# A change to a kernel

A Trainium2 kernel in raw Bass. Each change is traced through the code before it is run; then its result is given, and at the end why.

## The inputs

The reference program's inputs, by name, type and shape:

~~~text
x: float32 [16, 100, 128]
ctx_1024: float32 [16, 1444, 128]
mask_BxSxS2_ik0: int32 [16, 100, 1444]
mask_Bx1x1xS2_ik0: int32 [16, 1, 1, 1444]
L0_xattn_W: float32 [128, 128]
L0_xattn_b: float32 [128]
L0_ffn_routers: float32 [4, 128, 16]
L0_ffn_W1: float32 [16, 128, 512]
L0_ffn_W2: float32 [16, 512, 128]
L1_xattn_wq: float32 [128, 128]
L1_xattn_bq: float32 [128]
L1_xattn_wk: float32 [128, 128]
L1_xattn_bk: float32 [128]
L1_xattn_wv: float32 [128, 128]
L1_xattn_bv: float32 [128]
L1_xattn_wo: float32 [128, 128]
L1_xattn_bo: float32 [128]
L1_ffn_W_r: float32 [128, 128]
L1_ffn_W_k: float32 [128, 128]
L1_ffn_W_v: float32 [128, 128]
L1_ffn_mu_r: float32 [128]
L1_ffn_mu_k: float32 [128]
L2_xattn_wq: float32 [128, 128]
L2_xattn_bq: float32 [128]
L2_xattn_wk: float32 [128, 128]
L2_xattn_bk: float32 [128]
L2_xattn_wv: float32 [128, 128]
L2_xattn_bv: float32 [128]
L2_xattn_wo: float32 [128, 128]
L2_xattn_bo: float32 [128]
L2_ffn_router_w: float32 [128, 64]
L2_ffn_router_b: float32 [64]
L2_ffn_w1: float32 [64, 128, 32]
L2_ffn_b1: float32 [64, 32]
L2_ffn_w2: float32 [64, 32, 128]
L2_ffn_b2: float32 [64, 128]
L2_ffn_sw1: float32 [2, 128, 256]
L2_ffn_sb1: float32 [2, 256]
L2_ffn_sw2: float32 [2, 256, 128]
L2_ffn_sb2: float32 [2, 128]
L3_xattn_Wq: float32 [128, 128]
L3_xattn_bq: float32 [128]
L3_xattn_Wkv: float32 [128, 256]
L3_xattn_bkv: float32 [256]
L3_xattn_Wproj: float32 [128, 128]
L3_xattn_bproj: float32 [128]
L3_xattn_gq: float32 [8]
L3_xattn_gk: float32 [8]
L3_ffn_Wg: float32 [128, 8]
L3_ffn_W1: float32 [8, 128, 512]
L3_ffn_b1: float32 [8, 512]
L3_ffn_W2: float32 [8, 512, 128]
L3_ffn_b2: float32 [8, 128]
~~~

## The kernel

This version passes the check below. Parts that the changes do not touch are left out, as marked.

~~~python
from contextlib import ExitStack
import concourse.bass as bass
from concourse import mybir
F32 = mybir.dt.float32
F32R = mybir.dt.float32r
I32 = mybir.dt.int32
U32 = mybir.dt.uint32
ALU = mybir.AluOpType
ACT = mybir.ActivationFunctionType
X = mybir.AxisListType.X
B, SQ, D = 16, 100, 128
SK = 1444
NT = B * SQ
KT = (SK + 127) // 128
KLAST = SK - 128 * (KT - 1)
H, HD = 16, 8
GH = 4
GROUPS = H // GH
GQ = GH * SQ
TG = 4
BG = B // TG
NTG = NT // TG
E0, FF, L0 = 16, 512, 4
FC = FF // 128
# ... lines 25 to 28 left out
E2, H2, K2 = 64, 32, 8
HC2 = E2 * H2 // 128
ES, HS2 = 2, 256
SC2 = ES * HS2 // 128
# ... lines 33 to 46 left out
    def done(self, ins):
        ins.then_inc(self.sem, 1)
        self.n += 1
        self.eng.wait_ge(self.sem, self.base + self.n)
# ... lines 51 to 62 left out
    def sb(self, name, shape, dtype=F32):
        return self.stack.enter_context(self.nc.sbuf_tensor(f"{self.tag}_{name}", shape, dtype))
    def ps(self, name, shape):
        return self.stack.enter_context(self.nc.psum_tensor(f"{self.tag}_{name}", shape, F32))
# ... lines 67 to 69 left out
    def sems(self, names):
        return [self.sem(n) for n in names.split()]
    def block(self):
        return self.stack.enter_context(self.nc.Block())
def setup(nc, k, ins):
    with Scope(nc, "setup") as c:
        x_in, filled, cut, made = c.sems("x_in filled cut made")
        block = c.block()
        @block.sync
        def _(sp):
            sp.dma_start(k.x[:, :, :], ins["x"].rearrange("b q d -> q b d")).then_inc(x_in, 16)
            sp.wait_ge(x_in, 16)
# ... lines 82 to 113 left out
        def _(dve):
            dve.wait_ge(made, 1)
            ch = Chain(dve, made)
            ch.n = 1
            ch.done(dve.tensor_reduce(k.groupmask[:, :], k.headmask[:, :].rearrange("p (g j) -> p j g", j=GH), X, ALU.add))
            ch.done(dve.tensor_reduce(k.first[:, :], k.inhead[:, :, :], X, ALU.add))
            ch.done(dve.tensor_scalar(k.negident[:, :], k.ident[0:H, 0:H], -1.0, None, ALU.mult))
def layernorm(nc, k, tag, rows_to=None, loads=None, fills=None):
    with Scope(nc, tag) as c:
        centred = c.sb("centred", [SQ, B, D])
        square = c.sb("square", [SQ, B, D]) if rows_to is None else rows_to
        total, mean, spread, var, std, inv = (c.sb(n, [SQ, B]) for n in "total mean spread var std inv".split())
        turned = c.ps("turned", [128, TG, 512])
        step, centred_ready, squared, var_ready, std_ready, xn_ready, turned_ready, copied = c.sems(
            "step centred squared var std xn turned copied")
        halves = [slice(h * B // 2, (h + 1) * B // 2) for h in range(2)]
        block = c.block()
        if loads is not None:
            @block.sync
            def _(sp):
                loads(sp)
        if fills is not None:
            @block.gpsimd
            def _(pool):
                fills(pool)
# ... lines 139 to 158 left out
        def _(pe):
            for g in range(TG):
                pe.wait_ge(xn_ready, g + 1)
                for j in range(BG):
                    last = pe.transpose(turned[:, g, j * SQ:(j + 1) * SQ], square[:, g * BG + j, :], k.ident[0:SQ, 0:SQ])
                last.then_inc(turned_ready, 1)
        @block.scalar
        def _(act):
            act.preload_act_table(ACT.Sqrt)
            for h, s in enumerate(halves):
                act.wait_ge(centred_ready, h + 1)
                act.activation(square[:, s, :], centred[:, s, :], ACT.Square).then_inc(squared, 1)
            for h, s in enumerate(halves):
                act.wait_ge(var_ready, h + 1)
                act.activation(std[:, s], var[:, s], ACT.Sqrt).then_inc(std_ready, 1)
            for g in range(TG):
                act.wait_ge(turned_ready, g + 1)
                act.copy(k.xnT[:, g * NTG:(g + 1) * NTG], turned[:, g, 0:NTG]).then_inc(copied, 1)
def l0_attention(nc, k, m, ins):
    with Scope(nc, "l0a") as c:
        w = c.sb("w", [128, D])
        bias = c.sb("b", [128, 1])
        (w_in,) = c.sems("w_in")
        def loads(sp):
# ... lines 183 to 191 left out
        logits = c.sb("logits", [SQ, 2, SK])
        probs = c.sb("probs", [SQ, 2, SK])
        probsT = c.sb("probsT", [128, 2, KT, SQ])
        negmax = c.sb("negmax", [SQ, 2])
        total = c.sb("total", [SQ, 2])
        inv = c.sb("inv", [SQ, 2])
        ps = c.ps("ps", [128, 2, 3 * 512])
        py = c.ps("py", [128, 2, 512])
# ... lines 200 to 204 left out
        q1_ready, scored, masked, maxed, exped, turned, kept, outed, added, step = c.sems(
            "q1_ready scored masked maxed exped turned kept outed added step")
        block = c.block()
# ... lines 208 to 350 left out
PAIRS = 2
PC = 2 * (HD + 1)
VC = GROUPS * PAIRS * PC
UNITS = KT * GROUPS
SPAN = 3
SLOTS = UNITS // SPAN
NP = 6
# ... lines 358 to 362 left out
class KeyMaker:
    ROUND = B // L0
    KU = 12
    HALF = KT // 2
    RING = 4
    def __init__(self, nc, o, store, ins):
        self.store, self.ins = store, ins
# ... lines 370 to 379 left out
        self.w_in, self.filled = o.sems("kw_in filled")
# ... lines 381 to 387 left out
    def loads(self, sp):
# ... lines 389 to 407 left out
    def values_act(self, act, b, t, bank):
# ... lines 409 to 412 left out
        at = (t % self.HALF) * VC
        act.copy(self.vst[:, half % 2, :, at:at + VC].rearrange("p n (h e) -> p n h e", e=HD + 1)[:, :, :, 0:HD],
                 bank[:, 0:3 * D].rearrange("p (n h e) -> p n h e", n=3, e=HD)).then_inc(self.v_kept, 1)
    def values_sp(self, sp, b):
        for part in range(2):
            half = 2 * b + part
            sp.wait_ge(self.v_kept, b * KT + (part + 1) * self.HALF)
            at = part * self.HALF * VC
# ... lines 421 to 447 left out
    def keys_act(self, act, b, banks):
# ... lines 449 to 454 left out
        def keep(layer, ci, x):
# ... lines 456 to 459 left out
            act.activation(self.made[:, self.place(b, layer), a:a + m], banks[self.BANK[x]][:, 0:m], ACT.Identity,
                           bias=self.cols[:, layer - 1:layer]).then_inc(self.k_kept, 1)
# ... lines 462 to 513 left out
    def keys_sp(self, sp, b):
        def out(layer):
# ... lines 516 to 519 left out
            at = self.place(b, layer)
# ... lines 521 to 529 left out
def heads_attention(nc, k, ins, layer, store):
    masked, normed = layer == 2, layer == 3
    with Scope(nc, f"a{layer}") as c:
# ... lines 533 to 541 left out
        w_in, wo_in, cols_in, cleared, stack_made = c.sems("w_in wo_in cols_in cleared stack_made")
# ... lines 543 to 555 left out
        def loads(sp):
# ... lines 557 to 571 left out
        def fills(pool):
# ... lines 573 to 576 left out
            for h in range(H):
                g, p, j = h // GH, h % GH // 2, h % 2
                at = 32 * g + (HD + 1) * j
# ... lines 580 to 590 left out
        probs = c.sb("probs", [128, NP, SPAN * GQ])
# ... lines 592 to 594 left out
        own = c.sb("own", [128, PAIRS, SQ])
# ... lines 596 to 622 left out
        bias_full, prod_ready, bound_full, flag_ready, parted = c.sems("bias_full prod_ready bound_full flag_ready parted")
        scored, exped, mixed, qstack_ready = c.sems("scored exped mixed qstack_ready")
        numer_free, own_ready, den_full, att_ready, y_full, added = c.sems(
            "numer_free own_ready den_full att_ready y_full added")
        counted, v_kept = c.sems("counted v_kept")
        max_full, max_free, turned, shift_ready, row_ready = c.sems("max_full max_free turned shift_ready row_ready")
        d_step, f_step, a_step, m_step = c.sems("d_step f_step a_step m_step")
        block = c.block()
# ... lines 631 to 633 left out
        def _(sp):
            for b in range(1, B):
                for half in range(2):
                    sp.wait_ge(k_low, 2 * b - 1 + half)
                    load_keys(sp, b, half)
                if b >= 2:
                    sp.wait_ge(mixed, (b - 1) * KT)
                    load_values(sp, b)
        @block.tensor
        def _(pe):
# ... lines 644 to 656 left out
            for n in range(TG * GROUPS):
                at, g = divmod(n, GROUPS)
# ... lines 659 to 664 left out
                to = score[:, (n % 6) * 512:(n % 6) * 512 + NTG]
# ... lines 666 to 691 left out
            def maxima(b):
# ... lines 693 to 698 left out
                for h in range(H):
                    pe.wait_ge(max_free, b * H + h + 1)
                    g = h // GH
                    for a, m in KCHUNKS:
                        at = (h % 2) * 1536 + a
# ... lines 704 to 713 left out
            def scores(b, s, shifted):
# ... lines 715 to 717 left out
                for i in range(SPAN):
                    t, g = divmod(s * SPAN + i, GROUPS)
                    to = slot_ps[:, n % 2, i, 0:GQ]
# ... lines 721 to 771 left out
        def _(act):
# ... lines 773 to 792 left out
            for n in range(0, TG * GROUPS, 2):
                at, g = divmod(n, GROUPS)
# ... lines 795 to 807 left out
        def _(dve):
# ... lines 809 to 853 left out
            for n in range(1, TG * GROUPS, 2):
                at, g = divmod(n, GROUPS)
                dve.wait_ge(stacked, n + 1)
                dve.tensor_copy(qrep[:, g, at * BG:(at + 1) * BG, :],
                                score[:, (n % 6) * 512:(n % 6) * 512 + NTG].rearrange("p (b q) -> p b q", q=SQ)).then_inc(rep_dve, 1)
            for half in range(2):
                dve.wait_ge(k_high, half + 1)
                low = kstack[64:128, 0, half * KHALF:(half + 1) * KHALF]
                dve.tensor_tensor(low, kraw[64:128, half, :], low.bitcast(F32), ALU.subtract).then_inc(k_low, 1)
# ... lines 863 to 872 left out
            def low_keys(b, half):
                dve.wait_ge(k_high, 2 * b + half + 1)
                low = kstack[64:128, b % 2, half * KHALF:(half + 1) * KHALF]
                dve.tensor_tensor(low, kraw[64:128, half, :], low.bitcast(F32), ALU.subtract).then_inc(k_low, 1)
# ... lines 877 to 887 left out
            def mask_values(b):
                dve.wait_ge(v_in[b % 2], 16 * (b // 2) + 16)
                dve.tensor_tensor(v[:, b % 2, :, :], v[:, b % 2, :, :],
                                  keep[:, b, :].unsqueeze(2).to_broadcast([128, KT, VC]), ALU.mult).then_inc(v_kept, 1)
            def maxima(b):
                if b:
                    dve.wait_ge(scored, b * SLOTS)
                if masked:
                    dve.tensor_copy(batchrow[:, :], k.ident[0:B, b:b + 1].to_broadcast([B, GQ])).then_inc(row_ready, 1)
# ... lines 897 to 900 left out
                dve.wait_ge(turned, b + 1)
                dve.tensor_tensor(shift[:, :, :], misc[0:H, 0:SQ].unsqueeze(1).to_broadcast([H, H, SQ]),
                                  k.negident[:, :].unsqueeze(2).to_broadcast([H, H, SQ]), ALU.mult).then_inc(shift_ready, 1)
            def batches(shifted):
# ... lines 905 to 917 left out
                if shifted:
                    dve.sem_inc(max_free, 2)
                dve.wait_ge(bias_full, 1)
                fin.done(dve.tensor_tensor(bo[:, :], bo[:, :], misc[0:SQ, 0:D], ALU.add))
                fin.done(dve.tensor_tensor(k.x[:, :, :], k.x[:, :, :], bo[:, :].unsqueeze(1).to_broadcast([SQ, B, D]), ALU.add))
                dve.sem_inc(biased, 1)
                for b in range(B + 1):
# ... lines 925 to 928 left out
                    if b:
                        dve.wait_ge(mixed, b * KT)
                        fin.done(dve.tensor_scalar(own[:, :, :], numer_[:, :, 0, :], k.first[:, 0:1], None, ALU.mult))
                        dve.scalar_tensor_tensor(own[:, :, :], numer_[:, :, 1, :], k.first[:, 1:2], own[:, :, :],
                                                 ALU.mult, ALU.add).then_inc(own_ready, 1)
                        dve.wait_ge(own_ready, b)
                        dve.sem_inc(numer_free, 1)
                    if b + 1 < B:
                        high_keys(b + 1, 0)
                    if b:
                        dve.wait_ge(den_full, b)
                        fin.done(dve.reciprocal(rden[:, :, :], misc[:, 0:PAIRS * SQ].rearrange("r (p q) -> r p q", p=PAIRS)))
                        dve.tensor_tensor(att[:, :, :], own[:, :, :], rden[:, :, :], ALU.mult).then_inc(att_ready, 1)
# ... lines 942 to 944 left out
                    if b:
                        dve.wait_ge(y_full, b)
                        dve.tensor_tensor(k.x[:, b - 1, :], k.x[:, b - 1, :], misc[0:SQ, 256:256 + D], ALU.add).then_inc(added, 1)
# ... lines 948 to 951 left out
                dve.wait_ge(added, B)
            dve.wait_ge(numer_free, 1)
            dve.wait_ge(flag_ready, 1)
            dve.sem_inc(parted, 1)
# ... lines 956 to 960 left out
def softmax_rows(dve, act_done, ch, logits, top, e, total, inv, probs, exp_ready, exped, E):
    wide = lambda a: a.unsqueeze(2).to_broadcast([SQ, B, E])
    ch.done(dve.tensor_reduce(top[:, :], logits[:, :, :], X, ALU.max))
    dve.tensor_tensor(e[:, :, :], logits[:, :, :], wide(top[:, :]), ALU.subtract).then_inc(exp_ready, 1)
    dve.wait_ge(exped, act_done)
    ch.done(dve.tensor_reduce(total[:, :], e[:, :, :], X, ALU.add))
    ch.done(dve.reciprocal(inv[:, :], total[:, :]))
    ch.done(dve.tensor_tensor(probs[:, :, :], e[:, :, :], wide(inv[:, :]), ALU.mult))
def first_largest(dve, ch, k, values, top, hit, onehot, E):
    wide = lambda a: a.unsqueeze(2).to_broadcast([SQ, B, E])
    back = k.backwards[0:SQ, 0:E].unsqueeze(1).to_broadcast([SQ, B, E])
    ch.done(dve.tensor_reduce(top[:, :], values[:, :, :], X, ALU.max))
    ch.done(dve.tensor_tensor(hit[:, :, :], values[:, :, :], wide(top[:, :]), ALU.is_equal))
    ch.done(dve.tensor_tensor(hit[:, :, :], hit[:, :, :], back, ALU.mult))
    best = k.best
    ch.done(dve.tensor_reduce(best[:, :], hit[:, :, :], X, ALU.max))
    ch.done(dve.tensor_tensor(onehot[:, :, :], wide(best[:, :]), back, ALU.is_equal))
def l1_ffn(nc, k, ins):
    with Scope(nc, "f1") as c:
        w = c.sb("w", [128, 3, D])
        mu = c.sb("mu", [128, 4])
        (w_in,) = c.sems("w_in")
        def loads(sp):
            for n, name in enumerate(("W_rT", "W_kT", "W_vT")):
                sp.dma_start(w[:, n, :], ins[name]).then_inc(w_in, 16)
            sp.dma_start(mu[:, 0:1], ins["mu_r"]).then_inc(w_in, 16)
            sp.dma_start(mu[:, 1:2], ins["mu_k"]).then_inc(w_in, 16)
        layernorm(nc, k, "ln1f", loads=loads)
        xr = c.sb("xr", [128, B, SQ])
        xk = c.sb("xk", [128, B, SQ])
        act_k = c.sb("act_k", [128, NT])
        sq_k = c.sb("sq_k", [128, NT])
        gate = c.sb("gate", [SQ, B, D])
        part = c.sb("part", [SQ, B, D])
        ps = c.ps("ps", [128, TG, 512])
        pv = c.ps("pv", [128, TG, 512])
        k_full, relued, squared, r_full, gated, v_full, step = c.sems(
            "k_full relued squared r_full gated v_full step")
        block = c.block()
        @block.vector
        def _(dve):
            ch = Chain(dve, step)
            xn = k.xnT[:, :].rearrange("p (b q) -> p b q", q=SQ)
            dve.wait_ge(w_in, 80)
            ch.done(dve.tensor_scalar(mu[:, 2:4], mu[:, 0:2], -1.0, 1.0, ALU.mult, ALU.add))
            for n, t in ((1, xk), (0, xr)):
                ch.done(dve.tensor_scalar(t[:, :, :], xn, mu[:, n:n + 1], None, ALU.mult))
                ch.done(dve.scalar_tensor_tensor(t[:, :, 1:SQ], xn[:, :, 0:SQ - 1], mu[:, 2 + n:3 + n],
                                                 t[:, :, 1:SQ], ALU.mult, ALU.add))
            for g in range(TG):
                dve.wait_ge(relued, g + 1)
                dve.tensor_tensor(sq_k[:, g * NTG:(g + 1) * NTG], act_k[:, g * NTG:(g + 1) * NTG],
                                  act_k[:, g * NTG:(g + 1) * NTG], ALU.mult).then_inc(squared, 1)
            for g in range(TG):
                dve.wait_ge(v_full, g + 1)
                dve.wait_ge(gated, g + 1)
                s = slice(g * BG, (g + 1) * BG)
                ch.done(dve.tensor_tensor(part[:, s, :], gate[:, s, :],
                                          pv[0:SQ, g, :].rearrange("q (b d) -> q b d", d=D), ALU.mult))
                ch.done(dve.tensor_tensor(k.x[:, s, :], k.x[:, s, :], part[:, s, :], ALU.add))
        @block.tensor
        def _(pe):
            pe.wait_ge(step, 3)
            for g in range(TG):
                pe.matmul(ps[:, g, 0:NTG], w[:, 1, :], xk[:, g * BG:(g + 1) * BG, :],
                          start=True, stop=True).then_inc(k_full, 1)
            pe.wait_ge(step, 5)
            for g in range(TG):
                pe.wait_ge(relued, g + 1)
                for j in range(BG):
                    last = pe.matmul(ps[0:SQ, g, j * D:(j + 1) * D], xr[:, g * BG + j, :], w[:, 0, :],
                                     start=True, stop=True)
                last.then_inc(r_full, 1)
            for g in range(TG):
                pe.wait_ge(squared, g + 1)
                for j in range(BG):
                    b = g * BG + j
                    last = pe.matmul(pv[0:SQ, g, j * D:(j + 1) * D], sq_k[:, b * SQ:(b + 1) * SQ], w[:, 2, :],
                                     start=True, stop=True)
                last.then_inc(v_full, 1)
        @block.scalar
        def _(act):
            for g in range(TG):
                act.wait_ge(k_full, g + 1)
                act.activation(act_k[:, g * NTG:(g + 1) * NTG], ps[:, g, 0:NTG], ACT.Relu).then_inc(relued, 1)
            for g in range(TG):
                act.wait_ge(r_full, g + 1)
# ... lines 1048 to 1209 stand in the diff
        self.w2 = o.sb("w2", [128, 2, FC, D])
        self.b1 = o.sb("b1", [128, 2, FC])
        self.loaded = o.sems("w_in0 w_in1")
        self.ins = ins
    def load(self, sp, e, j):
        ins = self.ins
        sp.dma_start(self.w1[:, j, :], ins["L3_W1"][e]).then_inc(self.loaded[j], 16)
        sp.dma_start(self.w2[:, j, :, :], ins["L3_W2"][e].rearrange("(c p) d -> p c d", p=128)).then_inc(self.loaded[j], 16)
        sp.dma_start(self.b1[:, j, :], ins["L3_b1"][e]).then_inc(self.loaded[j], 16)
def all_experts(nc, k, experts, E, func, gates, acc):
    with Scope(nc, "f3d") as c:
        w1, w2, b1, w_in = experts.w1, experts.w2, experts.b1, experts.loaded
        own = c.sb("own", [SQ, 2, B])
        hidden = c.sb("hidden", [128, 2, FC, NTG])
        ph = c.ps("ph", [128, 4, 512])
        py = c.ps("py", [128, 2, 512])
        h_full, h_ready, y_full, y_added, own_ready, step = c.sems(
            "h_full h_ready y_full y_added own_ready step")
        block = c.block()
        HALVES = E // 2
        @block.sync
        def _(sp):
            with sp.Fori(1, HALVES) as i:
                for j in range(2):
                    sp.wait_ge(y_full, TG * (2 * i + j) - TG + 2)
                    experts.load(sp, 2 * i + j, j)
        W_IN = 48
        @block.tensor
        def _(pe):
            def up(e, i, j, g):
                s = TG * e + g
                if g == 0:
                    pe.wait_ge(w_in[j], W_IN * i + W_IN)
                for ci in range(FC):
                    pe.wait_ge(h_ready, FC * s + ci + 1)
                    pe.matmul(ph[:, ci, 0:NTG], w1[:, j, ci * 128:(ci + 1) * 128], k.xnT[:, g * NTG:(g + 1) * NTG],
                              start=True, stop=True).then_inc(h_full, 1)
            def down(e, j, g, prev=0):
                s = TG * e + g - prev
                pe.wait_ge(h_ready, FC * s + 2 * FC)
                pe.wait_ge(y_added, s + 1)
                gg = (g - prev) % TG
                for jb in range(BG):
                    for ci in range(FC):
                        last = pe.matmul(py[0:SQ, gg % 2, jb * D:(jb + 1) * D], hidden[:, gg % 2, ci, jb * SQ:(jb + 1) * SQ],
                                         w2[:, j, ci, :], start=(ci == 0), stop=(ci == FC - 1))
                last.then_inc(y_full, 1)
            up(0, 0, 0, 0)
            for g in range(1, TG):
                up(0, 0, 0, g)
                down(0, 0, g, 1)
            up(1, 0, 1, 0)
            down(1, 0, 0, 1)
            for g in range(1, TG):
                up(1, 0, 1, g)
                down(1, 1, g, 1)
            with pe.Fori(1, HALVES) as i:
                for j in range(2):
                    for g in range(TG):
                        up(2 * i + j, i, j, g)
                        down(2 * i + j, j if g else 1 - j, g, 1)
            down(E, 1, 0, 1)
        @block.scalar
        def _(act):
            act.sem_inc(h_ready, FC)
            act.preload_act_table(func)
            def ups(e, i, j):
                act.wait_ge(w_in[j], W_IN * i + W_IN)
                for g in range(TG):
                    s = TG * e + g
                    act.wait_ge(y_full, s + 1)
                    for ci in range(FC):
                        act.wait_ge(h_full, FC * s + ci + 1)
                        act.activation(hidden[:, g % 2, ci, :], ph[:, ci, 0:NTG], func,
                                       bias=b1[:, j, ci:ci + 1]).then_inc(h_ready, 1)
            act.sem_inc(y_full, 2)
            with act.Fori(0, HALVES) as i:
# ... lines 1287 to 1289 left out
        def _(dve):
            dve.sem_inc(y_added, 2)
            def adds(e, j):
                dve.tensor_copy(own[:, j, :], gates[:, :, e]).then_inc(own_ready, 1)
                dve.wait_ge(own_ready, e + 1)
                for g in range(TG):
                    s = TG * e + g
                    dve.wait_ge(y_full, s + 3)
                    for jb in range(BG):
                        b = g * BG + jb
                        dve.scalar_tensor_tensor(acc[:, b, :], py[0:SQ, g % 2, jb * D:(jb + 1) * D], own[:, j, b:b + 1],
                                                 acc[:, b, :], ALU.mult, ALU.add).then_inc(step, 1)
                    dve.wait_ge(step, s * BG + BG)
                    dve.sem_inc(y_added, 1)
            with dve.Fori(0, HALVES) as i:
                adds(2 * i, 0)
                adds(2 * i + 1, 1)
def l0_round(nc, k, m, maker, ins, layer):
    rows_, router = m.rows, m.router
    with Scope(nc, f"f0r{layer}") as c:
# ... lines 1310 to 1315 left out
        earlier = c.sb("earlier", [SQ, E0, E0])
        first, end = c.sb("first", [SQ, E0]), c.sb("end", [SQ, E0])
# ... lines 1318 to 1322 left out
        top, best, total, gate = (c.sb(n, [SQ, B]) for n in "top best total gate".split())
# ... lines 1324 to 1326 left out
        w1 = c.sb("w1", [128, 2, FF])
        hidden = c.sb("hidden", [128, 2, FC, 128])
        ph = c.ps("ph", [128, 2, 512])
        py = c.ps("py", [128, 2, 512])
        pt = c.ps("pt", [128, 2, 512])
        pr = c.ps("pr", [128, 2, 512])
        (routed, exp_ready, exped, scanned, counted, slot_ready, expert_ready, sorted_, turned, xsT_ready,
# ... lines 1334 to 1337 left out
        block = c.block()
        xs_in = c.sems(" ".join(f"xs_in{i}" for i in range(BLOCKS // GB)))
        fetched = c.sems(" ".join(f"fetched{g}" for g in range(TG)))
        more = layer < L0 - 1
# ... lines 1342 to 1358 left out
        def choose(ch, dve, s, scores):
            n = s.stop - s.start
            wide = lambda a: a.unsqueeze(2).to_broadcast([SQ, n, E0])
            back = k.backwards[0:SQ, 0:E0].unsqueeze(1).to_broadcast([SQ, n, E0])
            ch.done(dve.tensor_reduce(top[:, s], scores, X, ALU.max))
            ch.done(dve.tensor_tensor(hit[:, s, :], scores, wide(top[:, s]), ALU.is_equal))
            ch.done(dve.tensor_tensor(hit[:, s, :], hit[:, s, :], back, ALU.mult))
            ch.done(dve.tensor_reduce(best[:, s], hit[:, s, :], X, ALU.max))
            ch.done(dve.tensor_tensor(m.onehot[:, :, s].rearrange("q e b -> q b e"), wide(best[:, s]), back, ALU.is_equal))
            ch.done(dve.tensor_tensor(m.shifted[:, s, :], scores, wide(top[:, s]), ALU.subtract))
        @block.sync
        def _(sp):
            if layer == 0:
                for e in range(E0):
                    sp.dma_start(m.w1[:, e, :], ins["L0_W1"][e]).then_inc(m.up_in, 16)
# ... lines 1374 to 1385 left out
        def _(pool):
            if layer == 0:
                for e in range(E0):
                    pool.dma_start(m.w2[:, e, :, :], ins["L0_W2"][e].rearrange("(c p) d -> p c d", p=128)).then_inc(m.weights_in, 16)
            pool.wait_ge(slot_ready, 1)
            if layer == 0:
                pool.wait_ge(m.cleared, 16 * -(-BLOCKS * 128 // NT))
# ... lines 1393 to 1409 left out
        def _(pe):
# ... lines 1411 to 1459 left out
            def up(s, j):
                pe.wait_ge(w1_ready, s + 1)
                pe.wait_ge(silued, s + 1)
                pe.wait_ge(xsT_ready, s // GB + 1)
                for ci in range(FC):
                    last = pe.matmul(ph[:, j, ci * 128:(ci + 1) * 128], w1[:, j, ci * 128:(ci + 1) * 128],
                                     xsT[:, s // GB % 2, s % GB, :], start=True, stop=True)
                last.then_inc(up_full, 1)
            def down(s, j):
                pe.wait_ge(silued, s + 1 + C)
                pe.wait_ge(ys_ready, s + 1)
                pe.sem_inc(parted, 1)
                ex = pe.value_load(expert[0:1, s:s + 1] if isinstance(s, int) else expert[0:1, bass.ds(s, 1)],
                                   min_val=0, max_val=E0 - 1)
                for ci in range(FC):
                    last = pe.matmul(py[:, j, 0:D], hidden[:, j, ci, :], m.w2[:, bass.ds(ex, 1), ci, :],
                                     start=(ci == 0), stop=(ci == FC - 1))
                last.then_inc(down_full, 1)
            def group(i, head, tail):
                for n in range(GB):
                    s = i * GB + n
                    up(s, n % 2)
                    if not (head and n == 0):
                        down(s - 1, (n - 1) % 2)
                    if s < len(late) * KT:
                        values_between(s)
                    if n == 1 and not tail:
                        turn(i + 1)
                if tail:
                    down(BLOCKS - 1, (BLOCKS - 1) % 2)
            def turn(i):
                pe.wait_ge(xs_in[i], 16)
                if i >= 2:
                    pe.wait_ge(xsT_ready, i - 1)
                for n in range(GB):
                    last = pe.transpose(pt[:, i % 2, n * 128:(n + 1) * 128], xs[:, i * GB + n, :], k.ident[:, :])
                last.then_inc(turned, 1)
# ... lines 1497 to 1511 left out
            def route(g):
                pe.wait_ge(copied, g + 1)
                routes(pe, g, pt[:, g % 2, :], NTG)
# ... lines 1515 to 1523 left out
        def _(act):
# ... lines 1525 to 1538 left out
            def group(i, head, tail):
                for n in range(GB):
                    s = i * GB + n
                    act.wait_ge(up_full, s + 2)
                    act.wait_ge(down_full, s + 1)
                    act.activation(hidden[:, n % 2, :, :], ph[:, n % 2, :].rearrange("p (c q) -> p c q", q=128),
                                   ACT.Silu).then_inc(silued, 1)
                    if s < len(late) * KT:
                        maker.values_act(act, late[s // KT], s % KT, spare[s % 2])
# ... lines 1548 to 1559 left out
        def _(dve):
# ... lines 1561 to 1594 left out
            def weigh(s, j):
                ex = dve.value_load(expert[0:1, s:s + 1] if isinstance(s, int) else expert[0:1, bass.ds(s, 1)],
                                    min_val=0, max_val=E0 - 1)
                dve.tensor_copy(w1[:, j, :], m.w1[:, bass.ds(ex, 1), :]).then_inc(w1_ready, 1)
# ... lines 1599 to 1603 left out
            def group(i, head, tail):
# ... lines 1605 to 1626 left out
            def scale(g):
                s = slice(g * BG, (g + 1) * BG)
                dve.wait_ge(fetched[g], 16 * BG)
                by = gate[:, s].unsqueeze(2).to_broadcast([SQ, BG, D])
                dve.tensor_tensor(rows_[:, s, :], rows_[:, s, :], by, ALU.mult).then_inc(scaled, 1)
                if not more:
                    dve.wait_ge(scaled, g + 1)
                    ch.done(dve.tensor_tensor(k.x[:, s, :], k.x[:, s, :], rows_[:, s, :], ALU.add))
            maker.keys_dve(dve, late[0], banks)
            def pick(g):
                dve.wait_ge(routed_next, g + 1)
                choose(ch, dve, slice(g * BG, (g + 1) * BG),
                       pt[0:SQ, g % 2, NTG:NTG + BG * E0].rearrange("q (b e) -> q b e", e=E0))
                dve.sem_inc(picked, 1)
# ... lines 1641 to 1658 left out
        self.w1 = o.sb("w1", [128, E0, FF])
        self.w2 = o.sb("w2", [128, E0, FC, D])
        self.rows = o.sb("rows", [SQ, B, D])
        self.router = o.sb("router", [128, L0, E0])
# ... lines 1663 to 1671 left out
def l3_ffn(nc, k, ins):
    with Scope(nc, "f3") as o:
        gates = o.sb("gates", [SQ, B, E3])
        experts = Experts(o, ins)
        with Scope(nc, "f3r") as c:
            wg = c.sb("wg", [128, E3])
            b2 = c.sb("b2", [E3, D])
            (r_in,) = c.sems("r_in")
            def loads(sp):
# ... lines 1681 to 1685 left out
            logits, e, probs, hit, one1, one2, rest, pos, before, keep, left = (
# ... lines 1687 to 1689 left out
            top, total, inv, g1, g2, den = (c.sb(n, [SQ, B]) for n in "top total inv g1 g2 den".split())
            gatesT = c.sb("gatesT", [E3, NT])
            ps = c.ps("ps", [128, 512])
            pc = c.ps("pc", [128, 512])
            pt = c.ps("pt", [128, TG, 512])
            routed, exp_ready, exped, ones_ready, counted, gated, turned, turned_in, b2_full, step = c.sems(
# ... lines 1696 to 1721 left out
            def _(act):
                act.preload_act_table(ACT.Exp)
                act.wait_ge(exp_ready, 1)
                act.activation(e[:, :, :], e[:, :, :], ACT.Exp).then_inc(exped, 1)
                act.wait_ge(turned, 1)
                act.copy(gatesT[:, :].rearrange("e (g t) -> e g t", g=TG), pt[0:E3, :, 0:NTG]).then_inc(turned_in, 1)
            @block.vector
            def _(dve):
                ch = Chain(dve, step)
                wide = lambda a: a.unsqueeze(2).to_broadcast([SQ, B, E3])
# ... lines 1732 to 1774 left out
        block = c.block()
        @block.sync
        def _(sp):
            sp.dma_start(out.rearrange("b q d -> q b d"), k.x[:, :, :]).then_inc(stored, 16)
            sp.wait_ge(stored, 16)
# ... lines 1780 to 1785 left out
        k.xnT = c.sb("xnT", [128, NT])
        k.ident = c.sb("ident", [128, 128])
# ... lines 1788 to 1792 left out
        k.ones = c.sb("ones", [128, 128])
# ... lines 1794 to 1797 left out
        k.first = c.sb("first", [128, 2])
# ... lines 1799 to 1836 left out
    for n, (q, kk, v, o, turn) in {
        1: ("L1_xattn_wq", "L1_xattn_wk", "L1_xattn_wv", "L1_xattn_wo", False),
        2: ("L2_xattn_wq", "L2_xattn_wk", "L2_xattn_wv", "L2_xattn_wo", True),
    }.items():
# ... lines 1841 to 1858 left out
    ins = {n: nc.dram_tensor(f"in_{n}", a.shape, mybir.dt.from_np(a.dtype), kind="ExternalInput").ap()
           for n, a in arrays.items()}
# ... lines 1861 to 1864 left out
~~~

## The check

Each version is built for the chip and then run in the instruction-level simulator with its race detector on. The run must end, and the outputs must be finite and agree with the reference within bounds. A version can fail by a data race, a semaphore race, a deadlock, NaN or inf, wrong values, a read of memory that it has not written, or a refusal by the build. The simulator fills memory that was never written with NaN and refuses most reads of bytes that still belong to an earlier tile.

## Change 1, to the kernel above

~~~diff
--- before.py
+++ after.py
@@ -1048,162 +1048,243 @@
                 act.activation(gate[:, g * BG:(g + 1) * BG, :], ps[0:SQ, g, :].rearrange("q (b d) -> q b d", d=D),
                                ACT.Sigmoid).then_inc(gated, 1)
 def l2_ffn(nc, k, ins):
+    CH = HC2 + SC2
+    ORDER = tuple(range(HC2, CH)) + tuple(range(HC2))
     with Scope(nc, "f2") as c:
         router = c.sb("router", [128, E2])
         router_b = c.sb("router_b", [SQ, E2])
-        w1 = c.sb("w1", [128, (HC2 + SC2) * 128])
-        b1 = c.sb("b1", [128, HC2 + SC2])
-        w2 = c.sb("w2", [128, HC2 + SC2, D])
+        w1 = c.sb("w1", [128, CH * 128])
+        b1 = c.sb("b1", [128, CH])
+        w2 = c.sb("w2", [128, CH, D])
         b2 = c.sb("b2", [2 * E2, D])
         picked = c.sb("picked", [E2, HC2, 128])
         picker = c.sb("picker", [2 * E2, HC2, 128], F32R)
         sb2 = c.sb("sb2", [ES, D])
-        (w_in,) = c.sems("w_in")
+        w_in, r_in, cut, picker_in = c.sems("w_in r_in cut picker_in")
         def loads(sp):
-            for t, name in ((router[:, :], "router_w"), (w1[:, 0:HC2 * 128], "w1"), (w1[:, HC2 * 128:], "sw1"),
+            sp.dma_start(router[:, :], ins["router_w"]).then_inc(r_in, 16)
+            sp.dma_start(router_b[:, :], ins["router_b"].partition_broadcast(SQ)).then_inc(r_in, 16)
+            for t, name in ((w1[:, 0:HC2 * 128], "w1"), (w1[:, HC2 * 128:], "sw1"),
                             (b1[:, 0:HC2], "b1"), (b1[:, HC2:], "sb1"), (w2[:, 0:HC2, :], "w2"),
                             (w2[:, HC2:, :], "sw2"), (b2[:, :], "b2"), (sb2[:, :], "sb2")):
                 sp.dma_start(t, ins[name]).then_inc(w_in, 16)
-            sp.dma_start(router_b[:, :], ins["router_b"].partition_broadcast(SQ)).then_inc(w_in, 16)
-        layernorm(nc, k, "ln2f", loads=loads)
-        logits, e, probs, left, chosen = (c.sb(n, [SQ, B, E2]) for n in "logits e probs left chosen".split())
-        weights = c.sb("weights", [SQ, B, 2, E2])
-        top, total, inv = (c.sb(n, [SQ, B]) for n in "top total inv".split())
-        best8 = c.sb("best8", [SQ, B, K2])
-        weightsT = c.sb("weightsT", [2 * E2, NT])
-        own = c.sb("own", [2 * E2, BG, SQ], F32R)
-        hidden = c.sb("hidden", [128, HC2 + SC2, NTG])
-        ph = c.ps("ph", [128, 3, 512])
-        pw = c.ps("pw", [128, 3, 512])
-        py = c.ps("py", [128, 2, 512])
-        (routed, exp_ready, exped, top_done, weighted, turned, weightsT_ready, own_ready,
-         h_full, h_free, w_full, h_ready, scaled, y_full, y_added, step, cut, picker_in) = c.sems(
-            "routed exp_ready exped top_done weighted turned weightsT own_ready h_full h_free w_full "
-            "h_ready scaled y_full y_added step cut picker_in")
-        block = c.block()
-        CH = HC2 + SC2
-        @block.sync
-        def _(sp):
-            sp.wait_ge(cut, 3)
-            for part in range(2):
-                sp.dma_start(picker[part * E2:(part + 1) * E2, :, :].bitcast(F32), picked[:, :, :]).then_inc(picker_in, 16)
-        @block.gpsimd
-        def _(pool):
+        def fills(pool):
             band = picked[:, :, :].rearrange("e c (j f) -> e (c j) f", f=H2)
             pool.memset(picked[:, :, :], 1.0).then_inc(cut, 1)
             for n, sign in enumerate((-1, 1)):
                 pool.wait_ge(cut, n + 1)
                 pool.affine_select(out=band, in_=band, pattern=[[sign, E2], [0, H2]], base=0, channel_multiplier=-sign,
                                    compare_op=ALU.is_ge, fill=0.0).then_inc(cut, 1)
+            pool.wait_ge(cut, 3)
+            for part in range(2):
+                pool.dma_start(picker[part * E2:(part + 1) * E2, :, :].bitcast(F32), picked[:, :, :]).then_inc(picker_in, 16)
+        layernorm(nc, k, "ln2f", loads=loads, fills=fills)
+        e = c.sb("e", [SQ, B, E2])
+        probs, left, chosen = (c.sb(n, [SQ, BG, E2]) for n in "probs left chosen".split())
+        weights = c.sb("weights", [SQ, BG, 2, E2])
+        top, total, inv = (c.sb(n, [SQ, BG]) for n in "top total inv".split())
+        best8 = c.sb("best8", [SQ, BG, K2])
+        own = c.sb("own", [2 * E2, 2, BG, SQ], F32R)
+        hidden = c.sb("hidden", [128, 2, CH, NTG])
+        yT = c.sb("yT", [128, 2, NTG])
+        sbcol = c.sb("sbcol", [128, 2])
+        ph = c.ps("ph", [128, 3, 512])
+        pw = c.ps("pw", [128, 2, 512])
+        py = c.ps("py", [128, 2, 512])
+        pt = c.ps("pt", [128, 512])
+        routed, logits_kept, exp_ready, exped, top_done, weighted, turned, own_ready = c.sems(
+            "routed logits_kept exp_ready exped top_done weighted turned own_ready")
+        up_full, h_ready, w_full, scaled, y_full, y_kept, back_full, added, step, bias_full, bias_kept = c.sems(
+            "up_full h_ready w_full scaled y_full y_kept back_full added step bias_full bias_kept")
+        logit_ps = (py[:, 1, :], pw[:, 0, :], pw[:, 1, :], py[:, 1, :])
+        block = c.block()
+        @block.tensor
+        def _(pe):
+            def route(g):
+                if g == 3:
+                    pe.wait_ge(logits_kept, 1)
+                for j in range(BG):
+                    b = g * BG + j
+                    last = pe.matmul(logit_ps[g][0:SQ, j * E2:(j + 1) * E2], k.xnT[:, b * SQ:(b + 1) * SQ], router[:, :], start=True, stop=True)
+                last.then_inc(routed, 1)
+            def up(g, s):
+                n = g * CH + s
+                if n >= 3:
+                    pe.wait_ge(h_ready, n - 2)
+                ci = ORDER[s]
+                pe.matmul(ph[:, n % 3, 0:NTG], w1[:, ci * 128:(ci + 1) * 128], k.xnT[:, g * NTG:(g + 1) * NTG],
+                          start=True, stop=True).then_inc(up_full, 1)
+            def turn(g):
+                pe.wait_ge(weighted, g + 1)
+                if g == 0:
+                    pe.wait_ge(bias_kept, 1)
+                if g >= 2:
+                    pe.wait_ge(added, g - 1)
+                for j in range(BG):
+                    last = pe.transpose(pt[:, j * SQ:(j + 1) * SQ], weights[:, j, :, :].rearrange("q n e -> q (n e)"),
+                                        k.ident[0:SQ, 0:SQ])
+                last.then_inc(turned, 1)
+            def pick(g, ci):
+                n = g * HC2 + ci
+                if n >= 2:
+                    pe.wait_ge(scaled, n - 1)
+                if n < 2:
+                    pe.wait_ge(logits_kept, n + 2)
+                if ci == 0:
+                    pe.wait_ge(own_ready, g + 1)
+                pe.matmul(pw[:, n % 2, 0:NTG], picker[:, ci, :], own[:, g % 2, :, :], start=True, stop=True).then_inc(w_full, 1)
+            def down(g, s):
+                ci = ORDER[s]
+                if s == 0 and g >= 2:
+                    pe.wait_ge(y_kept, g - 1)
+                if s == 0 and g == 1:
+                    pe.wait_ge(logits_kept, TG)
+                if s < SC2:
+                    pe.wait_ge(h_ready, g * CH + s + 1)
+                else:
+                    pe.wait_ge(scaled, g * HC2 + ci + 1)
+                pe.matmul(py[:, g % 2, 0:NTG], w2[:, ci, :], hidden[:, g % 2, s, :], start=(s == 0), stop=False)
+            def back(g):
+                pe.wait_ge(y_kept, g + 1)
+                pe.wait_ge(own_ready, min(g + 2, TG))
+                if g:
+                    pe.wait_ge(added, g)
+                for j in range(BG):
+                    last = pe.transpose(pt[0:SQ, j * D:(j + 1) * D], yT[:, g % 2, j * SQ:(j + 1) * SQ], k.ident[:, :])
+                last.then_inc(back_full, 1)
+            pe.wait_ge(r_in, 32)
+            route(0)
+            pe.wait_ge(w_in, 128)
+            for s in range(CH):
+                up(0, s)
+                if s in (3, 7, 11):
+                    route((s + 1) // 4)
+                if s == 12:
+                    pe.matmul(pt[:, 0:2], sb2[:, :], k.ones[0:ES, 0:2], start=True, stop=True).then_inc(bias_full, 1)
+                if s == 13:
+                    turn(0)
+            pe.wait_ge(picker_in, 32)
+            for g in range(TG):
+                for s in range(CH):
+                    if g + 1 < TG:
+                        up(g + 1, s)
+                    if 2 <= s < CH - 2:
+                        pick(g, s - 2)
+                    down(g, s)
+                    if s == 3 and g:
+                        back(g - 1)
+                    if s == 15 and g + 1 < TG:
+                        turn(g + 1)
+                pe.matmul(py[:, g % 2, 0:NTG], b2[:, :], own[:, g % 2, :, :].bitcast(F32), start=False, stop=True).then_inc(y_full, 1)
+            back(TG - 1)
+        @block.scalar
+        def _(act):
+            def silu(g, s):
+                n = g * CH + s
+                ci = ORDER[s]
+                act.wait_ge(up_full, n + 1)
+                act.activation(hidden[:, g % 2, s, :], ph[:, n % 3, 0:NTG], ACT.Silu, bias=b1[:, ci:ci + 1]).then_inc(h_ready, 1)
+            def keep_weights(g):
+                act.wait_ge(turned, g + 1)
+                act.copy(own[:, g % 2, :, :], pt[:, 0:NTG].rearrange("e (b q) -> e b q", q=SQ)).then_inc(own_ready, 1)
+            def keep_outputs(g):
+                act.wait_ge(y_full, g + 1)
+                act.activation(yT[:, g % 2, :], py[:, g % 2, 0:NTG], ACT.Identity, bias=sbcol[:, 0:1]).then_inc(y_kept, 1)
+            act.preload_act_table(ACT.Exp)
+            act.wait_ge(exp_ready, 1)
+            act.activation(e[:, 0:BG, :], e[:, 0:BG, :], ACT.Exp).then_inc(exped, 1)
+            act.preload_act_table(ACT.Silu)
+            for s in range(CH):
+                silu(0, s)
+                if s == 12:
+                    act.wait_ge(bias_full, 1)
+                    act.copy(sbcol[:, :], pt[:, 0:2]).then_inc(bias_kept, 1)
+                if s == 15:
+                    keep_weights(0)
+            act.preload_act_table(ACT.Exp)
+            act.wait_ge(exp_ready, TG)
+            act.activation(e[:, BG:, :], e[:, BG:, :], ACT.Exp).then_inc(exped, 1)
+            act.preload_act_table(ACT.Silu)
+            act.wait_ge(bias_kept, 1)
+            for g in range(TG):
+                for s in range(CH):
+                    if g + 1 < TG:
+                        silu(g + 1, s)
+                    if s == 1 and g:
+                        keep_outputs(g - 1)
+                    if s == 15 and g + 1 < TG:
+                        keep_weights(g + 1)
+            keep_outputs(TG - 1)
         @block.vector
         def _(dve):
             ch = Chain(dve, step)
-            dve.wait_ge(w_in, 160)
-            dve.wait_ge(routed, 1)
-            ch.done(dve.tensor_tensor(logits[:, :, :], py[0:SQ, 0:2, :].rearrange("q g (b e) -> q (g b) e", e=E2),
-                                      router_b[:, :].unsqueeze(1).to_broadcast([SQ, B, E2]), ALU.add))
-            softmax_rows(dve, 1, ch, logits, top, e, total, inv, probs, exp_ready, exped, E2)
-            for b in range(B):
-                dve.max(best8[:, b, :], probs[:, b, :]).then_inc(top_done, 1)
-            for b in range(B):
-                dve.wait_ge(top_done, b + 1)
-                last = dve.match_replace(left[:, b, :], best8[:, b, :], probs[:, b, :], -1.0)
-                last.then_inc(top_done, 1)
-            dve.wait_ge(top_done, 2 * B)
-            ch.done(dve.tensor_scalar(chosen[:, :, :], left[:, :, :], -1.0, None, ALU.is_equal))
-            ch.done(dve.tensor_tensor(chosen[:, :, :], chosen[:, :, :], probs[:, :, :], ALU.mult))
-            ch.done(dve.tensor_reduce(total[:, :], best8[:, :, :], X, ALU.add))
-            ch.done(dve.reciprocal(inv[:, :], total[:, :]))
-            ch.done(dve.tensor_tensor(left[:, :, :], chosen[:, :, :], inv[:, :].unsqueeze(2).to_broadcast([SQ, B, E2]),
-                                      ALU.mult))
-            ch.done(dve.tensor_copy(weights[:, :, 0, :].bitcast(F32R), left[:, :, :]))
-            dve.tensor_tensor(weights[:, :, 1, :].bitcast(F32R), left[:, :, :], weights[:, :, 0, :],
-                              ALU.subtract).then_inc(weighted, 1)
-            dve.wait_ge(weightsT_ready, TG)
-            def group(g, first):
-                if not first:
-                    dve.wait_ge(y_full, g)
-                dve.tensor_copy(own[:, :, :], weightsT[:, :].rearrange("e (g b q) -> e g b q", g=TG, q=SQ)[:, g, :, :])\
-                    .then_inc(own_ready, 1)
+            wide = lambda a: a.unsqueeze(2).to_broadcast([SQ, BG, E2])
+            def logits(g):
+                s = slice(g * BG, (g + 1) * BG)
+                dve.wait_ge(routed, g + 1)
+                dve.tensor_tensor(e[:, s, :], logit_ps[g][0:SQ, 0:BG * E2].rearrange("q (b e) -> q b e", e=E2),
+                                  router_b[:, :].unsqueeze(1).to_broadcast([SQ, BG, E2]), ALU.add).then_inc(logits_kept, 1)
+                dve.wait_ge(logits_kept, g + 1)
+                ch.done(dve.tensor_reduce(top[:, :], e[:, s, :], X, ALU.max))
+                dve.tensor_tensor(e[:, s, :], e[:, s, :], wide(top[:, :]), ALU.subtract).then_inc(exp_ready, 1)
+                dve.wait_ge(exp_ready, g + 1)
+            def softmax(g):
+                s = slice(g * BG, (g + 1) * BG)
+                dve.wait_ge(exped, 1 if g == 0 else 2)
+                ch.done(dve.tensor_reduce(total[:, :], e[:, s, :], X, ALU.add))
+                ch.done(dve.reciprocal(inv[:, :], total[:, :]))
+                ch.done(dve.tensor_tensor(probs[:, :, :], e[:, s, :], wide(inv[:, :]), ALU.mult))
+                for j in range(BG):
+                    dve.max(best8[:, j, :], probs[:, j, :]).then_inc(top_done, 1)
+            def choose(g):
+                dve.wait_ge(top_done, (2 * g + 1) * BG)
+                for j in range(BG):
+                    dve.match_replace(left[:, j, :], best8[:, j, :], probs[:, j, :], -1.0).then_inc(top_done, 1)
+                dve.wait_ge(top_done, (2 * g + 2) * BG)
+                ch.done(dve.tensor_scalar(chosen[:, :, :], left[:, :, :], -1.0, None, ALU.is_equal))
+                ch.done(dve.tensor_tensor(chosen[:, :, :], chosen[:, :, :], probs[:, :, :], ALU.mult))
+            def weigh(g):
+                ch.done(dve.tensor_reduce(total[:, :], best8[:, :, :], X, ALU.add))
+                ch.done(dve.reciprocal(inv[:, :], total[:, :]))
+                ch.done(dve.tensor_tensor(left[:, :, :], chosen[:, :, :], wide(inv[:, :]), ALU.mult))
+                if g:
+                    dve.wait_ge(turned, g)
+                ch.done(dve.tensor_copy(weights[:, :, 0, :].bitcast(F32R), left[:, :, :]))
+                dve.tensor_tensor(weights[:, :, 1, :].bitcast(F32R), left[:, :, :], weights[:, :, 0, :],
+                                  ALU.subtract).then_inc(weighted, 1)
+                dve.wait_ge(weighted, g + 1)
+            def scale(g, ci):
+                n = g * HC2 + ci
+                dve.wait_ge(w_full, n + 1)
+                dve.wait_ge(h_ready, g * CH + SC2 + ci + 1)
+                dve.tensor_tensor(hidden[:, g % 2, SC2 + ci, :], hidden[:, g % 2, SC2 + ci, :], pw[:, n % 2, 0:NTG],
+                                  ALU.mult).then_inc(scaled, 1)
+            def add(g):
+                s = slice(g * BG, (g + 1) * BG)
+                dve.wait_ge(back_full, g + 1)
+                dve.tensor_tensor(k.x[:, s, :], k.x[:, s, :], pt[0:SQ, :].rearrange("q (b d) -> q b d", d=D),
+                                  ALU.add).then_inc(added, 1)
+            dve.wait_ge(r_in, 32)
+            logits(0)
+            softmax(0)
+            choose(0)
+            weigh(0)
+            for g in range(1, TG):
+                logits(g)
+            for g in range(TG):
+                more = g + 1 < TG
                 for ci in range(HC2):
-                    dve.wait_ge(w_full, g * HC2 + ci + 1)
-                    dve.wait_ge(h_ready, g * CH + ci + 1)
-                    dve.tensor_tensor(hidden[:, ci, :], hidden[:, ci, :], pw[:, ci % 3, 0:NTG], ALU.mult).then_inc(scaled, 1)
-                dve.wait_ge(y_full, g + 1)
-                dve.tensor_tensor(k.x[:, :, :].rearrange("q (g b) d -> q g b d", b=BG)[:, g, :, :],
-                                  k.x[:, :, :].rearrange("q (g b) d -> q g b d", b=BG)[:, g, :, :],
-                                  py[0:SQ, 0, :].rearrange("q (b d) -> q b d", d=D), ALU.add).then_inc(y_added, 1)
-            group(0, True)
-            with dve.Fori(1, TG) as g:
-                group(g, False)
-        @block.scalar
-        def _(act):
-            act.preload_act_table(ACT.Exp)
-            act.wait_ge(exp_ready, 1)
-            act.activation(e[:, :, :], e[:, :, :], ACT.Exp).then_inc(exped, 1)
-            act.sem_inc(h_free, 3)
-            def group(g):
-                for ci in range(CH):
-                    act.wait_ge(h_full, g * CH + ci + 1)
-                    if ci == 0:
-                        act.wait_ge(y_full, g) if not isinstance(g, int) or g > 0 else None
-                    act.activation(hidden[:, ci, :], ph[:, ci % 3, 0:NTG], ACT.Silu, bias=b1[:, ci:ci + 1]).then_inc(h_ready, 1)
-                    act.wait_ge(h_ready, g * CH + ci + 1)
-                    act.sem_inc(h_free, 1)
-            group(0)
-            for g in range(TG):
-                act.wait_ge(turned, g + 1)
-                act.copy(weightsT[:, g * NTG:(g + 1) * NTG], pw[:, g % 2, 0:NTG]).then_inc(weightsT_ready, 1)
-            with act.Fori(1, TG) as g:
-                group(g)
-        @block.tensor
-        def _(pe):
-            pe.wait_ge(w_in, 160)
-            for b in range(B):
-                last = pe.matmul(py[0:SQ, b // 8, (b % 8) * E2:(b % 8 + 1) * E2], k.xnT[:, b * SQ:(b + 1) * SQ],
-                                 router[:, :], start=True, stop=True)
-            last.then_inc(routed, 1)
-            xg = k.xnT[:, :].rearrange("p (g t) -> p g t", g=TG)
-            def up(g, ci):
-                pe.wait_ge(h_free, g * CH + ci + 1)
-                pe.matmul(ph[:, ci % 3, 0:NTG], w1[:, ci * 128:(ci + 1) * 128], xg[:, g, :],
-                          start=True, stop=True).then_inc(h_full, 1)
-            for ci in range(CH):
-                up(0, ci)
-            pe.wait_ge(weighted, 1)
-            for g in range(TG):
-                if g >= 2:
-                    pe.wait_ge(weightsT_ready, g - 1)
-                for j in range(BG):
-                    last = pe.transpose(pw[:, g % 2, j * SQ:(j + 1) * SQ],
-                                        weights[:, g * BG + j, :, :].rearrange("q n e -> q (n e)"), k.ident[0:SQ, 0:SQ])
-                last.then_inc(turned, 1)
-            pe.wait_ge(weightsT_ready, TG)
-            pe.wait_ge(picker_in, 32)
-            def group(g):
-                pe.wait_ge(own_ready, g + 1)
-                for ci in range(CH):
-                    if not isinstance(g, int):
-                        up(g, ci)
-                    if ci < HC2:
-                        if ci >= 3 or not isinstance(g, int):
-                            pe.wait_ge(scaled, g * HC2 + ci - 2 if ci >= 3 else g * HC2)
-                        pe.matmul(pw[:, ci % 3, 0:NTG], picker[:, ci, :], own[:, :, :],
-                                  start=True, stop=True).then_inc(w_full, 1)
-                pe.wait_ge(scaled, g * HC2 + HC2)
-                pe.wait_ge(h_ready, g * CH + CH)
-                if not isinstance(g, int):
-                    pe.wait_ge(y_added, g)
-                for j in range(BG):
-                    to = py[0:SQ, 0, j * D:(j + 1) * D]
-                    for ci in range(CH):
-                        pe.matmul(to, hidden[:, ci, j * SQ:(j + 1) * SQ], w2[:, ci, :], start=(ci == 0), stop=False)
-                    pe.matmul(to, own[:, j, :].bitcast(F32), b2[:, :], start=False, stop=False)
-                    last = pe.matmul(to, k.ones[0:ES, 0:SQ], sb2[:, :], start=False, stop=True)
-                last.then_inc(y_full, 1)
-            group(0)
-            with pe.Fori(1, TG) as g:
-                group(g)
+                    scale(g, ci)
+                    if ci == 1 and more:
+                        softmax(g + 1)
+                    if ci == 3 and g:
+                        add(g - 1)
+                    if ci == 5 and more:
+                        choose(g + 1)
+                    if ci == 8 and more:
+                        weigh(g + 1)
+            add(TG - 1)
+            dve.wait_ge(added, TG)
 class Experts:
     def __init__(self, o, ins):
         self.w1 = o.sb("w1", [128, 2, FF])
~~~

### Trace

1. The diff has one hunk, all in `l2_ffn`.
   - Sizes: HC2 = 16, SC2 = 4, CH = 20, and ORDER runs 16..19 then 0..15.
   - `loads` splits `w_in` into `r_in` (router, router_b) and `w_in` (eight tensors). `fills` moves the picker building into the layernorm block on Pool, its DMAs included.
   - Tiles: `e`, group-sized `probs/left/chosen/weights`, `own` and `hidden` doubled, new `yT`, `sbcol`. PSUM: ph 3, pw 2, py 2, pt 1.
   - New PE, ACT and DVE streams run unrolled over four groups. The output is now formed transposed ([D, tokens]) and turned back through `pt`.

2. Space. PSUM is 3+2+2+1 = 8 banks, and the layernorm's `turned` (4 banks) lives in an inner Scope closed before these. SBUF after the layernorm loses logits/e/probs/left/chosen (20480), weights 8192, weightsT 6400, own 1600, hidden 32000. It gains e 4096, three of 1024, weights 2048, own 3200, hidden 64000, yT 3200. The growth is roughly 11 KiB. The full total cannot be formed from the printed lines, but what is visible in this scope is near 117 KiB plus `k`, against about 208 KiB.

3. Load counts. `r_in`: two DMAs, waited at 32. `w_in`: w1, sw1, b1, sb1, w2, sw2, b2, sb2 = 8, waited at 128. `picker_in`: two, waited at 32. Each wait takes the full sum, so partial completions of several DMAs cannot satisfy it; the Trainium skill's DMA page warns about exactly the smaller waits. ACT reads `b1` without a load wait, but `act.wait_ge(up_full, n + 1)` follows matmuls issued after `pe.wait_ge(w_in, 128)`. DVE reads `router_b` after its own `r_in` wait.

4. Pool fill. memset gives cut 1, selects wait 1 and 2 and give 2 and 3, and `pool.wait_ge(cut, 3)` precedes the DMAs. The destination is bitcast to F32, so there is no cast. `picked` and `picker` belong to the outer scope, so an unfinished DMA past the layernorm block hits no freed memory; PE waits `picker_in` before the first pick.

5. PE first pass. `route(0)` writes py bank 1, columns 0..255. `up(0,s)` waits `h_ready, n - 2` from n = 3: silu n-3 has then finished, so ph slot n%3 is free. Routes 1, 2, 3 come at s = 3, 7, 11 into pw0, pw1, py1; the last waits `logits_kept, 1`, so DVE has read group 0. At s = 12 the bias matmul: sb2 [2,128] against ones [2,2] gives pt [128,2], the sum of the two shared biases per output column. Previously `k.ones[0:ES, 0:SQ]` with `sb2` gave the same sum.

6. Can this pass lock? ACT waits `exp_ready, 1`, which DVE gives after route(0) alone. Silu 0..12 follow the ups. At s = 12 ACT waits `bias_full`, issued right after up(0,12), which needs h_ready 10. `turn(0)` waits weighted 1 (DVE needs only exped 1) and bias_kept 1 (ACT after silu 12). ACT then does silu 13, 14, 15 as ups resume, and `keep_weights(0)` after turned 1. Next ACT waits `exp_ready, 4`: DVE logits 1..3 need routed 4, issued at s = 11. The pass drains.

7. `pt` is the shared bank, used by turn and back and read by two engines.
   - turn(1), loop 0, s = 15: it has no `added` wait. Is ACT's read of turn(0) over? pick(0,0) at s = 2 waited `own_ready, 1`, so yes.
   - back(0), loop 1, s = 3: waits own_ready 2, so keep_weights(1) has read.
   - turn(2): waits added 1. back(1): own_ready 3, added 1. turn(3): added 2. back(2): own_ready 4, added 2. back(3): own_ready min(5,4) = 4, added 3.
   
   Every write follows the last reader, so ACT and DVE never meet there.

8. `pw` and `py`. pick n = 0 waits logits_kept 2 (pw0 read by logits(1)); n = 1 waits 3 (pw1). n = 2 waits scaled 1, n = 63 waits scaled 62: the scale of n-2. down(0,0) takes unused py bank 0; down(1,0) waits logits_kept 4, freeing py1; down(2,0) waits y_kept 1, down(3,0) y_kept 2. Each accumulation has one start at s = 0 and its bank to itself until the b2 matmul's stop, so no second `first_mm` clears its bits, as the Trainium skill's PSUM page requires.

9. `hidden` indexing. down(g,s): for s < 4 it waits h_ready g·20+s+1, with weights ORDER[s] = 16..19. For s = 4, ci = 0, waiting scaled 16g+1; the scale wrote slot SC2+0 = 4. For s = 19, ci = 15, slot 19, scaled 16g+16. Silu used the same ORDER for w1 and b1. Reuse: silu(2,s) overwrites half 0 after up(2,s), issued in loop 1 after every down(0,·); the Trainium skill's TensorE page says matmuls complete in program order, so `up_full` covers those reads.

10. Other doubled buffers. keep_weights(2) overwrites own half 0 after turned 3, issued in loop 1, behind group 0's picks and b2 matmul. keep_outputs(2) overwrites yT half 0 after y_full 3, behind back(0) in loop 1. `sbcol` is written by ACT and read by ACT only after `act.wait_ge(bias_kept, 1)`.

11. DVE single buffers. softmax(g+1) rewrites total, inv, probs, best8 after weigh(g) waited all its readers through `done` and `weighted`. top_done: 4 maxima then 4 replaces per group; waits are 4 and 8 for g = 0, 28 and 32 for g = 3. `weights` is rewritten in weigh(g) only after `turned, g`. `top` is rewritten in logits(g) only after the subtraction's `exp_ready` wait.

12. Steady loop, g = 1, as a cycle hunt. PE s = 2 picks 0; s = 3 picks 1, then down, then back(0) needing y_kept 1. ACT gives it at s = 1 after silu(2,1), whose up PE has issued. DVE scales 0 and 1, does softmax(2) (exped 2 long past), then scales 2 and 3; pick 3 is at PE s = 5, after back(0), and down(1,4) and down(1,5) need only scales 0 and 1. Then add(0) has its back. PE s = 15 turn(2) needs weigh(2), after scale 8, from pick 8 at s = 10. ACT waits for turned 3 at its s = 15, behind silu(2,15), which PE feeds first. Last, g = 3: no ups; h_ready totals 80 and scale(3,15) wants 60+4+16 = 80. No cycle appears.

13. Values and operands. py = Σ w2ᵀ·hidden + b2ᵀ·own, [128,400]; Identity adds sbcol per partition; back turns [128,100] into [100,128] four times, filling all 512 columns that add reads. High and low weight halves go through as before, now written to F32R by ACT's copy straight from PSUM; both halves are already rounded. Each DVE instruction has at most one PSUM input, and Pool touches none. The builder's acceptance of an F32R output from ACT is not shown failing anywhere.

14. Forecast. No fault was found. The riskiest access is turn(1) overwriting `pt` without an `added` wait, and `pe.wait_ge(own_ready, g + 1)` in pick(0,0) closes it. What remains is the unseen SBUF total and builder checks. The version should pass.

Verdict before the run: it passes the check (chance of passing: 85 in 100).

### Result

The version passed the check. It also gave the right result on a Trainium2 chip.

## Why change 1 passed

A near version failed with a data race:

~~~text
PsumBankConflict: PSUM bank conflict (core 0): PE WRITE(f2_py) and the earlier DVE READ(f2_py) both use PSUM bank 6, partitions 0-31, and nothing orders them: the earlier instruction is DVE instruction #1119 and engine PE is only synchronized with DVE instructions through #1100.
Prior Instruction I-36809 : DVE TensorTensor wait:S[f2_routed]>=2 out=[dt.float32@f2_e_set+256:[[1024, 100], [1, 256]]] in=[dt.float32@f2_py_set+768:[[1024, 100], [1, 256]], dt.float32@f2_router_b_set:[[64, 100], [0, 4], [1, 64]]] op=AluOpType.add  update:S[f2_logits_kept]++1
[cut]
~~~

From that version to this one:

~~~diff
--- before.py
+++ after.py
@@ -1097,14 +1097,14 @@
         up_full, h_ready, w_full, scaled, y_full, y_kept, back_full, added, step, bias_full, bias_kept = c.sems(
             "up_full h_ready w_full scaled y_full y_kept back_full added step bias_full bias_kept")
+        logit_ps = (py[:, 1, :], pw[:, 0, :], pw[:, 1, :], py[:, 1, :])
         block = c.block()
         @block.tensor
         def _(pe):
             def route(g):
-                if g >= 2:
-                    pe.wait_ge(logits_kept, g - 1)
+                if g == 3:
+                    pe.wait_ge(logits_kept, 1)
                 for j in range(BG):
                     b = g * BG + j
-                    at = (g % 2) * BG * E2 + j * E2
-                    last = pe.matmul(py[0:SQ, 1, at:at + E2], k.xnT[:, b * SQ:(b + 1) * SQ], router[:, :], start=True, stop=True)
+                    last = pe.matmul(logit_ps[g][0:SQ, j * E2:(j + 1) * E2], k.xnT[:, b * SQ:(b + 1) * SQ], router[:, :], start=True, stop=True)
                 last.then_inc(routed, 1)
             def up(g, s):
@@ -1129,4 +1129,6 @@
                 if n >= 2:
                     pe.wait_ge(scaled, n - 1)
+                if n < 2:
+                    pe.wait_ge(logits_kept, n + 2)
                 if ci == 0:
                     pe.wait_ge(own_ready, g + 1)
@@ -1220,7 +1222,6 @@
             def logits(g):
                 s = slice(g * BG, (g + 1) * BG)
-                at = (g % 2) * BG * E2
                 dve.wait_ge(routed, g + 1)
-                dve.tensor_tensor(e[:, s, :], py[0:SQ, 1, at:at + BG * E2].rearrange("q (b e) -> q b e", e=E2),
+                dve.tensor_tensor(e[:, s, :], logit_ps[g][0:SQ, 0:BG * E2].rearrange("q (b e) -> q b e", e=E2),
                                   router_b[:, :].unsqueeze(1).to_broadcast([SQ, BG, E2]), ALU.add).then_inc(logits_kept, 1)
                 dve.wait_ge(logits_kept, g + 1)
~~~

The easiest place to break was where the router's logits share PSUM banks with PE while DVE is still reading. The Trainium skill's PSUM page gives the rule: two engines must not touch one bank × quadrant at once, even at disjoint columns.

The near version put all four groups in `py[:, 1, :]`, in halves chosen by `(g % 2) * BG * E2`, and had `route(g)` wait `logits_kept, g - 1`. For g = 2 that is 1, which covers only group 0's read. The prior DVE read in the message is group 1's: `f2_py_set+768` is 512 + 256, and it waits `f2_routed` >= 2. The PE write is `route(2)`, at the other half's columns: `route(3)` waits `logits_kept` 2 and `down(1, 0)` waits `logits_kept, TG`, so both follow that read. Columns were kept apart; the bank was not.

Here `logit_ps` gives groups 0 to 3 the banks py1, pw0, pw1, py1. Only group 3 reuses a logits bank, and `pe.wait_ge(logits_kept, 1)` puts it after the read of group 0, the only earlier reader there. Groups 1 and 2 write `pw` banks unused until then. The later users wait too: `pe.wait_ge(logits_kept, n + 2)` holds pick 0 until 2 and pick 1 until 3, and `down(1, 0)` waits `logits_kept, TG`.

The trace in hindsight. Steps 5 and 8 decided it: step 5 ties route 3 to `logits_kept, 1`, and step 8 gives waits 2, 3 and 4 for pw0, pw1 and py1. Two figures of step 2 run a little high: its "near 117 KiB" recounts to 118280 bytes, or 115.5 KiB, from the tiles declared in this scope, and its growth of "roughly 11 KiB" to 10424 bytes, or 10.2 KiB. Its conclusion stands. Step 14 named `turn(1)` on `pt` as the riskiest access; that access is properly closed, but the near run broke at the logits bank. The result settles the two things left open: the SBUF total, which rested on left-out lines, and the builder's acceptance of the F32R output from ACT.

To carry over. When PE refills a PSUM bank whose other columns another engine reads, count the wait against the last read of the whole bank, not of the same columns. When such a buffer moves to other banks, check that their next users wait for its readers.
